# Start-up and first trips of the gated block: split weight-load semaphore, first layer norm staged over two trips, per-engine instruction order in the attention loop

A Trainium2 kernel in raw Bass, reviewed for correctness before it was run.

## The reference

~~~python
import numpy as np
import jax
import jax.numpy as jnp
def _softmax(x, axis=-1):
    return jax.nn.softmax(x, axis=axis)
def _gelu(x):
    return jax.nn.gelu(x, approximate=True)
def _silu(x):
    return jax.nn.silu(x)
def _sigmoid(x):
    return jax.nn.sigmoid(x)
def _layernorm(x, axis=-1, eps=1e-05):
    m = jnp.mean(x, axis=axis, keepdims=True)
    v = jnp.var(x, axis=axis, keepdims=True)
    return (x - m) / jnp.sqrt(v + eps)
def _scatter_add(tgt, idx, src, axis=0):
    return tgt.at[idx].add(src)
def _segment_sum(src, seg, n):
    return jax.ops.segment_sum(src, seg, n)
kernel_name = 'mk_flamingo_gated_d1_seqx_r8_5c1ed3'
def setup_inputs(seed: int=0):
    np.random.seed(seed)
    _w = jnp.asarray
    def _rec_inputs():
        import jax
        import jax.numpy as jnp
        _rk = jax.random.key(seed)
        x = -0.0002928 + 1 * jax.random.normal(jax.random.fold_in(_rk, 1), (32, 128, 128), jnp.float32)
        _lenS = 128 - jax.random.randint(jax.random.fold_in(_rk, 7), (32,), 0, max(1, 128 // 4) + 1, jnp.int32)
        _lenS2 = 128 - jax.random.randint(jax.random.fold_in(_rk, 8), (32,), 0, max(1, 128 // 4) + 1, jnp.int32)
        _ctx_1024P = jax.random.normal(jax.random.fold_in(_rk, 11), (32, 16, 128), jnp.float32)
        _ctx_1024c = jax.random.dirichlet(jax.random.fold_in(_rk, 511), 0.3 * jnp.ones((16,), jnp.float32), (32, 128))
        _ctx_1024t = jnp.einsum('bsk,bkd->bsd', _ctx_1024c, _ctx_1024P)
        _ctx_1024t = _ctx_1024t * jax.lax.rsqrt(jnp.mean(jnp.square(_ctx_1024t)) + 1e-12) * 0.953939
        ctx_1024 = -1.39393e-06 + 0.999914 * (_ctx_1024t + 0.3 * jax.random.normal(jax.random.fold_in(_rk, 611), (32, 128, 128), jnp.float32))
        _validS = jnp.arange(128)[None, :] < _lenS[:, None]
        _validS2 = jnp.arange(128)[None, :] < _lenS2[:, None]
        _causal = jnp.tril(jnp.ones((128, 128), dtype=bool))
        mask_BxSxS2_bk1 = jnp.broadcast_to(_validS2[:, None, :], (32, 128, 128))
        _g = jax.random.normal(jax.random.fold_in(_rk, 9001), (2, 1), jnp.float32)
        _g = jnp.sign(_g) * jnp.maximum(jnp.abs(_g), 1.0) + (_g == 0) * 1.0
        g_xattn = _g[0]
        g_ffn = _g[1]
        return (x, ctx_1024, mask_BxSxS2_bk1, g_xattn, g_ffn)
    x, ctx_1024, mask_BxSxS2_bk1, g_xattn, g_ffn = _rec_inputs()
    def _L0_xattn_setup():
        import jax, jax.numpy as jnp
        import numpy as np
        B, S, D, H = (2, 256, 128, 16)
        HD = D // H
        def _split_heads(x):
            b, s, _ = x.shape
            return x.reshape(b, s, H, HD).transpose(0, 2, 1, 3)
        key = jax.random.key(seed)
        ks = jax.random.split(key, 12)
        scale = 1.0 / np.sqrt(D)
        inp = {'query': jax.random.normal(ks[0], (B, S, D), jnp.float32), 'key': jax.random.normal(ks[1], (B, S, D), jnp.float32), 'value': jax.random.normal(ks[2], (B, S, D), jnp.float32), 'mask': jnp.broadcast_to(jnp.triu(jnp.ones((S, S), jnp.bool_), k=1), (B, S, S)), 'Wq': jax.random.normal(ks[3], (D, D), jnp.float32) * scale, 'bq': jnp.zeros((D,), jnp.float32), 'Wk': jax.random.normal(ks[4], (D, D), jnp.float32) * scale, 'bk': jnp.zeros((D,), jnp.float32), 'Wv': jax.random.normal(ks[5], (D, D), jnp.float32) * scale, 'bv': jnp.zeros((D,), jnp.float32), 'Wo': jax.random.normal(ks[6], (D, D), jnp.float32) * scale, 'bo': jnp.zeros((D,), jnp.float32)}
        return inp
    _L0_xattn_all = _L0_xattn_setup()
    _L0_xattn_in = {k: v for k, v in _L0_xattn_all.items() if k in ('Wq', 'bq', 'Wk', 'bk', 'Wv', 'bv', 'Wo', 'bo')}
    del _L0_xattn_all
    def _L0_ffn_setup():
        import jax, jax.numpy as jnp
        import numpy as np
        MAX_THRESHOLD = 0.125
        key = jax.random.key(seed)
        ks = jax.random.split(key, 5)
        B, S, D, FF, E = (2, 256, 128, 512, 8)
        sd = 1.0 / np.sqrt(D)
        sf = 1.0 / np.sqrt(FF)
        return {'inputs': jax.random.normal(ks[0], (B, S, D), dtype=jnp.float32), 'Wg': jax.random.normal(ks[1], (D, E), dtype=jnp.float32) * sd, 'bg': jnp.zeros((E,), dtype=jnp.float32), 'Wt': jax.random.normal(ks[2], (D, 1), dtype=jnp.float32) * sd, 'bt': jnp.zeros((1,), dtype=jnp.float32), 'W1': jax.random.normal(ks[3], (E, D, FF), dtype=jnp.float32) * sd, 'b1': jnp.zeros((E, FF), dtype=jnp.float32), 'W2': jax.random.normal(ks[4], (E, FF, D), dtype=jnp.float32) * sf, 'b2': jnp.zeros((E, D), dtype=jnp.float32)}
    _L0_ffn_all = _L0_ffn_setup()
    _L0_ffn_in = {k: v for k, v in _L0_ffn_all.items() if k in ('Wg', 'bg', 'Wt', 'bt', 'W1', 'b1', 'W2', 'b2')}
    del _L0_ffn_all
    return {'x': x, 'ctx_1024': ctx_1024, 'mask_BxSxS2_bk1': mask_BxSxS2_bk1, 'g_xattn': g_xattn, 'g_ffn': g_ffn, 'L0_xattn_Wq': _L0_xattn_in['Wq'], 'L0_xattn_bq': _L0_xattn_in['bq'], 'L0_xattn_Wk': _L0_xattn_in['Wk'], 'L0_xattn_bk': _L0_xattn_in['bk'], 'L0_xattn_Wv': _L0_xattn_in['Wv'], 'L0_xattn_bv': _L0_xattn_in['bv'], 'L0_xattn_Wo': _L0_xattn_in['Wo'], 'L0_xattn_bo': _L0_xattn_in['bo'], 'L0_ffn_Wg': _L0_ffn_in['Wg'], 'L0_ffn_bg': _L0_ffn_in['bg'], 'L0_ffn_Wt': _L0_ffn_in['Wt'], 'L0_ffn_bt': _L0_ffn_in['bt'], 'L0_ffn_W1': _L0_ffn_in['W1'], 'L0_ffn_b1': _L0_ffn_in['b1'], 'L0_ffn_W2': _L0_ffn_in['W2'], 'L0_ffn_b2': _L0_ffn_in['b2']}
def reference(x, ctx_1024, mask_BxSxS2_bk1, g_xattn, g_ffn, L0_xattn_Wq, L0_xattn_bq, L0_xattn_Wk, L0_xattn_bk, L0_xattn_Wv, L0_xattn_bv, L0_xattn_Wo, L0_xattn_bo, L0_ffn_Wg, L0_ffn_bg, L0_ffn_Wt, L0_ffn_bt, L0_ffn_W1, L0_ffn_b1, L0_ffn_W2, L0_ffn_b2):
    import jax
    import jax.numpy as jnp
    def _L0_xattn_ref(query, key, value, mask, Wq, bq, Wk, bk, Wv, bv, Wo, bo):
        import jax, jax.numpy as jnp
        import numpy as np
        B, S, D, H = (2, 256, 128, 16)
        HD = D // H
        def _split_heads(x):
            b, s, _ = x.shape
            return x.reshape(b, s, H, HD).transpose(0, 2, 1, 3)
        q = _split_heads(query @ Wq.T + bq)
        k = _split_heads(key @ Wk.T + bk)
        v = _split_heads(value @ Wv.T + bv)
        scores = jnp.einsum('bhqd,bhkd->bhqk', q, k) / jnp.sqrt(jnp.float32(HD))
        scores = jnp.where(mask[:, None, :, :], jnp.finfo(scores.dtype).min, scores)
        attn = jax.nn.softmax(scores, axis=-1)
        ctx = jnp.einsum('bhqk,bhkd->bhqd', attn, v)
        merged = ctx.transpose(0, 2, 1, 3).reshape(query.shape[0], -1, D)
        out = merged @ Wo.T + bo
        return out
    def _L0_ffn_ref(inputs, Wg, bg, Wt, bt, W1, b1, W2, b2):
        import jax, jax.numpy as jnp
        import numpy as np
        MAX_THRESHOLD = 0.125
        x = inputs.reshape(-1, inputs.shape[-1])
        gate = jax.nn.softmax(x @ Wg + bg, axis=-1)
        thr = jax.nn.sigmoid(x @ Wt + bt) * MAX_THRESHOLD
        adapted = gate - thr
        mask = (adapted >= 0).astype(x.dtype)
        w = adapted * mask
        s = jnp.sum(w, axis=-1, keepdims=True)
        s = jnp.where(s == 0, jnp.ones_like(s), s)
        w = w / s
        h = jax.nn.gelu(jnp.einsum('td,edf->etf', x, W1) + b1[:, None, :])
        eo = jnp.einsum('etf,efd->etd', h, W2) + b2[:, None, :]
        out = jnp.einsum('te,etd->td', w, eo)
        return out.reshape(inputs.shape)
    x = x + jnp.tanh(g_xattn[0]) * _L0_xattn_ref(_layernorm(x, axis=-1), ctx_1024, ctx_1024, mask_BxSxS2_bk1, L0_xattn_Wq, L0_xattn_bq, L0_xattn_Wk, L0_xattn_bk, L0_xattn_Wv, L0_xattn_bv, L0_xattn_Wo, L0_xattn_bo)
    x = x + jnp.tanh(g_ffn[0]) * _L0_ffn_ref(_layernorm(x, axis=-1), L0_ffn_Wg, L0_ffn_bg, L0_ffn_Wt, L0_ffn_bt, L0_ffn_W1, L0_ffn_b1, L0_ffn_W2, L0_ffn_b2)
    return x
_drawn_inputs = setup_inputs
def setup_inputs(seed=0):
    import zlib
    import numpy as np
    out = dict(_drawn_inputs(seed))
    spreads = {'L0_xattn_bq': (0.0, 0.363),
     'L0_xattn_bk': (0.0, 0.8),
     'L0_xattn_bv': (0.0, 0.1),
     'L0_xattn_bo': (0.0, 0.1),
     'L0_ffn_bg': (0.0, 0.365),
     'L0_ffn_b1': (0.0, 0.1),
     'L0_ffn_b2': (0.0, 0.1)}
    factors = {}
    for name, (base, spread) in spreads.items():
        noise = np.random.default_rng([zlib.crc32(name.encode()), seed]).standard_normal(out[name].shape)
        drawn = base * np.exp(spread * noise) if base else spread * noise
        out[name] = jnp.asarray(drawn.astype(out[name].dtype))
    for name, factor in factors.items():
        out[name] = (out[name] * factor).astype(out[name].dtype)
    return out
~~~

## The kernel before

This version passed the check below.

Parts that the change does not touch are left out, as marked.

~~~python
from contextlib import ExitStack
import concourse.bass as bass
from concourse import mybir
F32 = mybir.dt.float32
F32R = mybir.dt.float32r
BF16 = mybir.dt.bfloat16
U8 = mybir.dt.uint8
I32 = mybir.dt.int32
ALU = mybir.AluOpType
ACT = mybir.ActivationFunctionType
AX = mybir.AxisListType
P = 128
B, S, D = 32, 128, 128
H, HD = 16, 8
E, FF = 8, 512
TOK = B * S
GB = 2
GT = GB * S
NG = B // GB
SLABS, ROWS = 4, 4
COMBOS = 4
FC = FF // P
CH = E * FC
BT = 512
NB = TOK // BT
TPB = BT // P
LAG = 4
HBUF = 8
NGATE = E + 1
EPS = 1e-5
SCALE = float(HD) ** -0.5
MASKED = -(2.0 ** 126)
MAX_THRESHOLD = 0.125
NW = 2 * E
BANKS = [["merged", "p23", "x2T", "gate"],
         ["p01", "p67", "heads"],
         ["inputs", "wo", "p45", "v"]]
OF_CUR = {"heads"}
OF_PRV = {"merged", "wo", "x2T", "gate"}
# ... lines 40 to 58 left out
def gated_block(nc, a):
# ... lines 60 to 62 left out
    with ctx:
        def sb(name, shape, dt, stack=ctx):
            return stack.enter_context(nc.sbuf_tensor(name, shape, dt))
        def sem(name):
            return ctx.enter_context(nc.semaphore(name))
# ... lines 68 to 150 left out
        scores = psum_a.enter_context(nc.psum_tensor("scores", [P, 4, 512], F32))
        misc = psum_a.enter_context(nc.psum_tensor("misc", [P, 3, 512], F32))
        heads = psum_a.enter_context(nc.psum_tensor("heads", [P, GB, GT], F32))
        psum_a.close()
        psum_b = ExitStack()
        ps_h = psum_b.enter_context(nc.psum_tensor("ps_h", [P, 4, BT], F32))
        ps_w = psum_b.enter_context(nc.psum_tensor("ps_w", [P, BT], F32))
        ps_t = psum_b.enter_context(nc.psum_tensor("ps_t", [P, TPB, D], F32))
        ps_y = psum_b.enter_context(nc.psum_tensor("ps_y", [P, 2, BT], F32))
        psum_b.close()
        psum_g = ExitStack()
        ps_wT = psum_g.enter_context(nc.psum_tensor("ps_wT", [P, 4, 1024], BF16))
        psum_g.close()
        x_in = sem("x_in")
        x_rest_in = sem("x_rest_in")
        waited = sem("waited")
        wts_in = sem("wts_in")
        ctx_in = sem("ctx_in")
        mask_in = sem("mask_in")
        w_in = sem("w_in")
        sel_in = sem("sel_in")
        const_pool = sem("const_pool")
        const_act = sem("const_act")
        bias_low_done = sem("bias_low_done")
        qk_w_done = sem("qk_w_done")
        ln1_stats = sem("ln1_stats")
        ln1_aggr = sem("ln1_aggr")
        ln1_pool = sem("ln1_pool")
        ln1_done = sem("ln1_done")
        pad_done = sem("pad_done")
        xn_scaled = sem("xn_scaled")
        xn_done = sem("xn_done")
        high_done = sem("high_done")
        part_done = sem("part_done")
# ... lines 185 to 229 left out
        weighted_done = sem("weighted_done")
        added = sem("added")
        t_full = sem("t_full")
        t_read = sem("t_read")
        y_stored = sem("y_stored")
        block = ctx.enter_context(nc.Block())
        N_WTS = 14 * 16
        def settle(eng):
            eng.sem_inc(waited, 1)
        def misc_wait_full(eng, what, it):
            k = bank_of(what)
            eng.wait_ge(misc_full[k], fills(what, it))
        def misc_wait_read(eng, what, it):
            k = bank_of(what)
            eng.wait_ge(misc_read[k], fills(what, it))
        def misc_wait_free(eng, what, it):
            k = bank_of(what)
            n = fills(what, it)
            if not (isinstance(n, int) and n == 1):
                eng.wait_ge(misc_read[k], n - 1)
        def last_heads(it):
            prv, cur, nxt = it
            if nxt is None and cur is None:
                return fills("heads", (NG - 2, NG - 1, None))
            return fills("p01" if nxt is not None else "heads", it) - 1
        def wait_count(eng, s, n):
            if not (isinstance(n, int) and n <= 0):
                eng.wait_ge(s, n)
        def fill_of(group, b, s):
            return group * (GB * SLABS // 2) + (b * (SLABS // 2) + s // 2 + 1)
        def loop(eng, body):
# ... lines 261 to 267 left out
        def wait_spare_loads(eng):
            eng.wait_ge(ctx_in, 16 * (NG + 1))
            eng.wait_ge(mask_in, 16 * (NG + 1))
            eng.wait_ge(w_in, 16 * (NG + 1))
        def loop_b(eng, body):
            body(0)
            body(1)
            with eng.Fori(2, NB) as g:
                body(g)
        @block.sync
        def _(sp):
            ctx_v = a["ctx"].rearrange("(g b p) d -> g p b d", p=P, b=GB)
            mask_v = a["mask"].rearrange("(g b) q k -> g q b k", b=GB)
            sp.dma_start(x_all[:, 0:GB, :], a["x"][0:GB * S, :].rearrange("(b p) d -> p b d", p=P)).then_inc(x_in, 16)
            sp.dma_start(ident[:], a["ident"]).then_inc(wts_in, 16)
            sp.dma_start(ctx_sb[:], ctx_v[0]).then_inc(ctx_in, 16)
            sp.dma_start(mask_words[:], mask_v[0]).then_inc(mask_in, 16)
            sp.dma_start(wqk_raw[:, SLABS * P:], a["wqk"][:, SLABS * P:]).then_inc(wts_in, 16)
            sp.dma_start(wqk_raw[:, 0:SLABS * P], a["wqk"][:, 0:SLABS * P]).then_inc(wts_in, 16)
            sp.dma_start(bqk[:], a["bqk"]).then_inc(wts_in, 16)
            sp.dma_start(low_rows[:], a["low_rows"]).then_inc(wts_in, 16)
            sp.dma_start(wv_raw, a["wvT"]).then_inc(wts_in, 16)
            sp.dma_start(bv_row[:], a["bv"].partition_broadcast(P)).then_inc(wts_in, 16)
            sp.dma_start(gates[:], a["g"].partition_broadcast(P)).then_inc(wts_in, 16)
            sp.dma_start(bo_row[:], a["bo"].partition_broadcast(P)).then_inc(wts_in, 16)
            sp.dma_start(wo_sb[:], a["woT"]).then_inc(wts_in, 16)
            sp.dma_start(wg_sb[:], a["wg"]).then_inc(wts_in, 16)
            sp.dma_start(bg_row[:], a["bg"].partition_broadcast(P)).then_inc(wts_in, 16)
            sp.dma_start(b1_sb[:], a["b1"]).then_inc(wts_in, 16)
            sp.dma_start(b2_sb[:], a["b2"]).then_inc(wts_in, 16)
            sp.dma_start(w_raw[:], a["w_ffn"][0]).then_inc(w_in, 16)
            sp.dma_start(x_all[:, GB:, :], a["x"][GB * S:, :].rearrange("(b p) d -> p b d", p=P)).then_inc(x_rest_in, 16)
            def body(prv, cur, nxt):
                it = (prv, cur, nxt)
                if nxt is not None:
                    dyn = prv is not None and not isinstance(prv, int)
                    ahead = cur + 2 if dyn else nxt + 1
                    at = bass.ds(ahead, 1) if dyn else ahead
                    misc_wait_full(sp, "inputs", it)
                    settle(sp)
                    sp.dma_start(ctx_sb[:], ctx_v[at]).then_inc(ctx_in, 16)
                if cur is not None:
                    sp.wait_ge(maxT_done, cur + 1)
                    settle(sp)
                    for j in range(2):
                        sp.dma_start(q_masked[24 + j:25 + j, :, :, :].rearrange("p s r q -> p (s r) q").bitcast(F32),
                                     maxT[H * j:H * j + H, :].bitcast(F32)).then_inc(max_in, 16)
                if nxt is not None:
# ... lines 316 to 319 left out
                    if cur is not None:
                        sp.wait_ge(scoresN_full[1], fill_of(cur, GB - 1, SLABS - 1))
                        settle(sp)
                    else:
                        sp.wait_ge(pad_done, 2)
                    for r in range(ROWS):
                        rows = slice(32 * r, 32 * r + 32)
                        sp.dma_start(k_masked[rows, :, r, :].bitcast(F32), k_stack[rows, :, :].bitcast(F32)).then_inc(km_in, 16)
                    sp.wait_ge(wsplit_done, nxt + 1)
                    settle(sp)
# ... lines 330 to 334 left out
                    if cur is not None:
                        sp.wait_ge(scoresT_full[1], fill_of(cur, GB - 1, SLABS - 1))
                        settle(sp)
                    sp.dma_start(k_cur[:].bitcast(F32), k_stack[:].bitcast(F32)).then_inc(kcur_in, 16)
                    for r in range(ROWS):
                        rows = slice(32 * r, 32 * r + 24)
                        sp.dma_start(q_masked[rows, :, r, :].bitcast(F32), q_stack[rows, :, :].bitcast(F32)).then_inc(qm_in, 16)
                    sp.wait_ge(maskcur_done, nxt + 1)
                    settle(sp)
                    sp.dma_start(mask_words[:], mask_v[at]).then_inc(mask_in, 16)
            loop(sp, body)
            out_v = a["out"].rearrange("(g t p) d -> g p t d", p=P, t=TPB)
            with sp.Fori(0, NB) as g:
                sp.wait_ge(t_read, g + 1)
                settle(sp)
                sp.dma_start(out_v[g], y_out[:]).then_inc(y_stored, 16)
            sp.wait_ge(y_stored, 16 * NB)
        @block.gpsimd
        def _(pool):
            nc.gpsimd.memset(power[:], -0.5).then_inc(const_pool, 1)
            nc.gpsimd.memset(v_pad[:], 0.0).then_inc(const_pool, 1)
            pool.wait_ge(const_pool, 2)
            vv = v_pad[:].rearrange("p b (hh o) c -> p (b hh) o c", o=2)
            nc.gpsimd.memset(vv[:, :, 0, 8:16], 1.0).then_inc(const_pool, 1)
            nc.gpsimd.memset(vv[:, :, 1, 24:32], 1.0).then_inc(const_pool, 1)
            for n, (lo, hi) in enumerate(((0, GB), (GB, B))):
                pool.wait_ge(ln1_aggr, hi)
                nc.gpsimd.tensor_scalar(rstd[:, lo:hi], mean_var[:, lo:hi, 1], EPS, 1.0, ALU.add, ALU.mult).then_inc(ln1_pool, 1)
                pool.wait_ge(ln1_pool, 4 * n + 1)
                nc.gpsimd.tensor_tensor(rstd[:, lo:hi], rstd[:, lo:hi], power[:, lo:hi], ALU.pow).then_inc(ln1_pool, 1)
                pool.wait_ge(ln1_pool, 4 * n + 2)
                nc.gpsimd.tensor_tensor(shift[:, lo:hi], mean_var[:, lo:hi, 0], rstd[:, lo:hi], ALU.mult).then_inc(ln1_pool, 1)
                pool.wait_ge(ln1_pool, 4 * n + 3)
                nc.gpsimd.tensor_scalar(shift[:, lo:hi], shift[:, lo:hi], -1.0, 0.0, ALU.mult, ALU.add).then_inc(ln1_pool, 1)
                pool.wait_ge(ln1_pool, 4 * n + 4)
                if n == 0:
                    for b in range(GB):
                        nc.gpsimd.tensor_scalar(xn[:, b, :], x_all[:, b, :], rstd[:, b:b + 1], shift[:, b:b + 1],
                                                ALU.mult, ALU.add).then_inc(xn_done, 1)
                    pool.wait_ge(wts_in, N_WTS)
                    pool.wait_ge(qk_w_done, 1)
                    nc.gpsimd.tensor_scalar(bo_row[:], bo_row[:], tanh_g[:, 0:1], 0.0, ALU.mult, ALU.add).then_inc(const_pool, 1)
            def body(prv, cur, nxt):
                if nxt is not None:
                    if cur is not None:
                        last = {None: (None, None, 0), 0: (None, 0, 1)}.get(prv if prv is None or isinstance(prv, int) else "x")
                        k = bank_of("inputs")
                        pool.wait_ge(misc_full[k], fills("inputs", last) if last else (cur - 1) * len(BANKS[k]) + fills("inputs", (0, 0, 0)))
                        settle(pool)
                        ts = bass.ds(cur * GB + GB, GB)
                        nc.gpsimd.tensor_tensor(xn[:], x_all[:, ts, :], rstd[:, ts].unsqueeze(2).to_broadcast([P, GB, D]),
                                                ALU.mult).then_inc(xn_scaled, 1)
                        pool.wait_ge(xn_scaled, cur + 1)
                        settle(pool)
                        nc.gpsimd.tensor_tensor(xn[:], xn[:], shift[:, ts].unsqueeze(2).to_broadcast([P, GB, D]),
                                                ALU.add).then_inc(xn_done, GB)
                if nxt is not None:
                    if cur is not None:
                        pool.wait_ge(scoresN_full[1], fill_of(cur, GB - 1, SLABS - 1))
                        settle(pool)
                    pool.wait_ge(mask_in, 16 * nxt + 16)
                    settle(pool)
                    nc.gpsimd.tensor_copy(mask_nxt[:], mask_words[:].bitcast(U8)).then_inc(masknxt_done, 1)
                if cur is not None:
                    if prv is not None:
                        misc_wait_read(pool, "wo", (prv, cur, nxt))
                        settle(pool)
                    nc.gpsimd.tensor_tensor(x_biased[:], x_all[:, bass.ds(cur * GB, GB), :],
                                            bo_row[:].unsqueeze(1).to_broadcast([P, GB, D]), ALU.add).then_inc(biased_done, 1)
                if prv is not None:
                    pool.wait_ge(var2_done, prv + 1)
                    settle(pool)
                    nc.gpsimd.tensor_tensor(rstd2[:], rstd2[:], power[:, 0:GB], ALU.pow).then_inc(rstd2_done, 1)
                if nxt is not None:
                    pool.wait_ge(w_in, 16 * nxt + 16)
                    settle(pool)
                    nc.gpsimd.tensor_copy(w_high[:, bass.ds(nxt, 1), :], w_raw[:]).then_inc(wsplit_high, 1)
                    pool.wait_ge(wsplit_high, nxt + 1)
                    settle(pool)
                    nc.gpsimd.tensor_tensor(w_low[:, bass.ds(nxt, 1), :], w_raw[:],
                                            w_high[:, bass.ds(nxt, 1), :].bitcast(F32), ALU.subtract).then_inc(wsplit_done, 1)
                    if cur is not None:
                        pool.wait_ge(scoresT_full[1], fill_of(cur, GB - 1, SLABS - 1))
                        settle(pool)
                    nc.gpsimd.tensor_copy(mask_cur[:], mask_words[:].bitcast(U8)).then_inc(maskcur_done, 1)
                if prv is not None:
                    pool.wait_ge(x2high_done, prv + 1)
                    settle(pool)
                    nc.gpsimd.tensor_tensor(x2_low[:, bass.ds(prv * GT, GT)], x2T[:],
                                            x2_high[:, bass.ds(prv * GT, GT)].bitcast(F32), ALU.subtract).then_inc(x2low_done, 1)
            pool.wait_ge(const_pool, 5)
            loop(pool, body)
            wait_spare_loads(pool)
            pool.wait_ge(x2high_done, NG)
            nc.gpsimd.memset(expert_wT[:], 0.0).then_inc(wT_zeroed, 1)
            nc.gpsimd.dma_start(sel_words[:], a["sel"]).then_inc(sel_in, 16)
            pool.wait_ge(sel_in, 16)
            nc.gpsimd.tensor_copy(sel[:].rearrange("p e m -> p (e m)"), sel_words[:].bitcast(U8)).then_inc(sel_done, 1)
            def body_b(g):
                for e in range(1, E):
                    pool.wait_ge(weighted_done, g * E + (e + 1))
                    if e > 1:
                        pool.wait_ge(added, g * (E - 1) + (e - 1))
                    nc.gpsimd.tensor_tensor(yT[:], yT[:], weighted[:, e % 2, :], ALU.add).then_inc(added, 1)
            loop_b(pool, body_b)
        @block.scalar
        def _(act):
            act.wait_ge(wts_in, N_WTS)
            nc.scalar.activation(tanh_g[:], gates[:], ACT.Tanh).then_inc(qk_w_done, 1)
            nc.scalar.activation(wqk_high[:, SLABS * P:], wqk_raw[:, SLABS * P:], ACT.Copy).then_inc(qk_w_done, 1)
            nc.scalar.activation(wqk_high[:, 0:SLABS * P], wqk_raw[:, 0:SLABS * P], ACT.Copy).then_inc(qk_w_done, 1)
            nc.scalar.activation(wv_high[:], wv_raw, ACT.Copy).then_inc(qk_w_done, 1)
            nc.scalar.activation(ident_b[:], ident[:], ACT.Copy).then_inc(const_act, 1)
            nc.scalar.activation(masked_ident[:], ident[:], ACT.Copy, scale=MASKED).then_inc(const_act, 1)
            def exp_slab(cur, b, s):
                act.wait_ge(scoresT_full[s % 2], fill_of(cur, b, s))
                wait_count(act, pv_done[s // 2], cur * GB + b)
                nc.scalar.activation(probs[:, s // 2, (s % 2) * 4 * S:(s % 2 + 1) * 4 * S], scores[:, s % 2, :],
                                     ACT.Exp, scale=SCALE).then_inc(scoresT_read[s % 2], 1)
            def body(prv, cur, nxt):
                it = (prv, cur, nxt)
                def parts(i):
                    what = f"p{i}{i + 1}"
                    misc_wait_full(act, what, it)
                    if i >= SLABS:
                        misc_wait_read(act, f"p{i - 4}{i - 3}", it)
                    for k in range(2):
                        nc.scalar.activation(part[:, (i + k) % 4, :], misc[:, bank_of(what), k * GT:(k + 1) * GT], ACT.Identity,
                                             scale=low_rows[:, i + k:i + k + 1],
                                             bias=bqk_low[:, i + k:i + k + 1]).then_inc(part_done, 1)
                if nxt is not None:
                    misc_wait_full(act, "inputs", it)
                    nc.scalar.activation(inT_high[:], misc[:, bank_of("inputs"), :], ACT.Copy).then_inc(high_done, 1)
                if prv is not None:
                    misc_wait_full(act, "merged", it)
                    nc.scalar.activation(mergedT[:], misc[:, bank_of("merged"), 0:GT], ACT.Copy).then_inc(misc_read[0], 1)
                if cur is not None:
                    act.wait_ge(max_full, cur + 1)
                    wait_count(act, max_in, cur * 32)
                    nc.scalar.activation(maxT[:], heads[0:2 * H, 0, :], ACT.Copy).then_inc(maxT_done, 1)
                if nxt is not None:
                    if cur is None:
                        act.wait_ge(bias_low_done, 1)
                    parts(0)
                if nxt is not None:
                    parts(2)
                if nxt is not None:
                    parts(4)
                    parts(6)
                if cur is not None:
                    for b in range(GB):
                        for s in range(SLABS):
                            exp_slab(cur, b, s)
                if prv is not None:
                    misc_wait_full(act, "x2T", it)
                    wait_count(act, x2low_done, prv)
                    nc.scalar.activation(x2T[:], misc[:, bank_of("x2T"), 0:GT], ACT.Copy).then_inc(misc_read[0], 1)
                if prv is not None:
                    misc_wait_read(act, "x2T", it)
                    nc.scalar.activation(x2_high[:, bass.ds(prv * GT, GT)], x2T[:], ACT.Copy).then_inc(x2high_done, 1)
                if cur is not None:
                    act.wait_ge(pv_done[1], cur * GB + GB)
                    nc.scalar.activation(headsT[:], heads[:], ACT.Copy).then_inc(headsT_done, 1)
            loop(act, body)
            act.wait_ge(g_dve, 2)
            nc.scalar.activation(g_exp[:], g_exp[:], ACT.Exp).then_inc(g_act, 1)
            nc.scalar.activation(g_thr[:], logits[:, :, E], ACT.Exp, scale=-1.0).then_inc(g_act, 1)
            act.wait_ge(wT_zeroed, 1)
            for q in range(4):
                act.wait_ge(g_full, q + 1)
                nc.scalar.activation(expert_wT[0:3 * E, 1024 * q:1024 * (q + 1)], ps_wT[0:3 * E, q, :], ACT.Copy).then_inc(g_copied, 1)
            wait_spare_loads(act)
            def body_b(g):
                for j in range(CH):
                    e = j // FC
                    act.wait_ge(h_full, g * CH + (j + 1))
                    wait_count(act, low2_done, g * CH + (j - HBUF + 1))
                    nc.scalar.activation(h_sb[:, j % HBUF, :], ps_h[:, j % 4, :], ACT.Gelu_apprx_tanh,
                                         bias=b1_sb[:, j:j + 1]).then_inc(h_done, 1)
                    if j % FC == 2:
                        act.wait_ge(wrow_full, g * E + (e + 1))
                        wait_count(act, weighted_done, g * E + (e - 1))
                        nc.scalar.activation(w_row[:, e % 2, :], ps_w[:], ACT.Copy).then_inc(wrow_done, 1)
            loop_b(act, body_b)
        @block.vector
        def _(dve):
            def ln1(lo, hi):
                for t in range(lo, hi):
                    nc.vector.bn_stats(stats[:, t, :], x_all[:, t, :]).then_inc(ln1_stats, 1)
                for t in range(lo, hi):
                    dve.wait_ge(ln1_stats, t + 1)
                    nc.vector.bn_aggr(mean_var[:, t, :], stats[:, t, :]).then_inc(ln1_aggr, 1)
            nc.vector.memset(q_masked[:].bitcast(F32), 0.0).then_inc(pad_done, 1)
            nc.vector.memset(k_masked[:].bitcast(F32), 0.0).then_inc(pad_done, 1)
            dve.wait_ge(x_in, 16)
            ln1(0, GB)
            dve.wait_ge(wts_in, N_WTS)
            nc.vector.tensor_tensor(bqk_low[:], bqk[:], low_rows[:], ALU.mult).then_inc(bias_low_done, 1)
            dve.wait_ge(qk_w_done, 4)
            nc.vector.tensor_tensor(wqk_low[:], wqk_raw, wqk_high[:].bitcast(F32), ALU.subtract).then_inc(qk_w_done, 1)
            nc.vector.tensor_tensor(wv_low[:], wv_raw, wv_high[:].bitcast(F32), ALU.subtract).then_inc(qk_w_done, 1)
            def max_slab(group, b, s):
                dve.wait_ge(scoresN_full[s % 2], fill_of(group, b, s))
                nc.vector.tensor_reduce(neg_max[:, b, ROWS * s:ROWS * s + ROWS],
                                        scores[:, 2 + s % 2, :].rearrange("p (r k) -> p r k", k=S),
                                        AX.X, ALU.max, negate=True).then_inc(scoresN_read[s % 2], 1)
            def body(prv, cur, nxt):
                it = (prv, cur, nxt)
                def stacks(i):
                    k = bank_of(f"p{i}{i + 1}")
                    dve.wait_ge(part_done, nxt * (2 * SLABS) + (i + 2))
                    for j in (i, i + 1):
                        dst = (k_stack if j < SLABS else q_stack)[:, j % SLABS, :]
                        ins = nc.vector.scalar_tensor_tensor(dst, misc[:, k, (j - i) * GT:(j - i + 1) * GT], bqk[:, j:j + 1],
                                                             part[:, j % 4, :].bitcast(F32), ALU.add, ALU.subtract)
                    ins.then_inc(misc_read[k], 1)
                if nxt is not None:
                    dve.wait_ge(high_done, nxt + 1)
                    nc.vector.tensor_tensor(inT_low[:], misc[:, bank_of("inputs"), :], inT_high[:].bitcast(F32),
                                            ALU.subtract).then_inc(misc_read[2], 1)
                if cur is not None:
                    max_slab(cur, 1, 2)
                    max_slab(cur, 1, 3)
                    for u in range(2):
                        dve.wait_ge(scoresN_read[u], fill_of(cur, GB - 1, SLABS - 1))
                    nc.vector.tensor_copy(max_parts[:, :, 0:H], neg_max[:]).then_inc(maxhigh_done, 1)
                    dve.wait_ge(maxhigh_done, cur + 1)
                    nc.vector.tensor_tensor(max_parts[:, :, H:2 * H], neg_max[:], max_parts[:, :, 0:H].bitcast(F32), ALU.subtract).then_inc(max_done, 1)
                if prv is not None:
                    misc_wait_full(dve, "wo", it)
                    dve.wait_ge(biased_done, prv + 1)
                    nc.vector.scalar_tensor_tensor(x_all[:, bass.ds(prv * GB, GB), :].rearrange("p b d -> p (b d)"),
                                                   misc[:, bank_of("wo"), 0:GT], tanh_g[:, 0:1], x_biased[:].rearrange("p b d -> p (b d)"),
                                                   ALU.mult, ALU.add).then_inc(misc_read[2], 1)
                if nxt is not None:
                    wait_count(dve, km_in, nxt * (ROWS * 16))
                    wait_count(dve, kcur_in, nxt * 16)
                    wait_count(dve, qm_in, nxt * (ROWS * 16))
                    stacks(0)
                if prv is not None:
                    misc_wait_read(dve, "wo", it)
                    settle(dve)
                    for b in range(GB):
                        nc.vector.bn_stats(stats2[:, b, :], x_all[:, bass.ds(prv * GB + b, 1), :].rearrange("p b d -> p (b d)")).then_inc(stats2_done, 1)
                if nxt is not None:
                    stacks(2)
                if prv is not None:
                    second_norm_var(prv)
                if nxt is not None:
                    stacks(4)
                if prv is not None:
                    for b in range(GB):
                        dve.wait_ge(rstd2_done, prv + 1)
                        settle(dve)
                        t = bass.ds(prv * GB + b, 1)
                        nc.vector.tensor_scalar(x2n[:, b, :], x_all[:, t, :].rearrange("p b d -> p (b d)"),
                                                mean_var2[:, b, 0:1], rstd2[:, b:b + 1], ALU.subtract, ALU.mult).then_inc(x2n_done, 1)
                if nxt is not None:
                    stacks(6)
                    if cur is None:
                        dve.wait_ge(x_rest_in, 16)
                        ln1(GB, B)
                        dve.wait_ge(const_pool, 4)
                if nxt is not None:
                    for s in range(SLABS):
                        max_slab(nxt, 0, s)
                    misc_wait_full(dve, "v", it)
                    if cur is not None:
                        dve.wait_ge(pv_done[1], cur * GB + GB)
                    for b in range(GB):
                        dst = bass.AP(v_pad, b * H * 32, [[GB * H * 32, P], [64, H // 2], [48, 2], [1, HD]])
                        ins = nc.vector.tensor_tensor(dst, misc[:, bank_of("v"), b * D:(b + 1) * D].rearrange("p (h o d) -> p h o d", o=2, d=HD),
                                                      bv_row[:].rearrange("p (h o d) -> p h o d", o=2, d=HD), ALU.add)
                    ins.then_inc(misc_read[2], 1)
                    max_slab(nxt, 1, 0)
                    max_slab(nxt, 1, 1)
                if prv is not None:
                    misc_wait_full(dve, "gate", it)
                    nc.vector.tensor_tensor(logits[:, bass.ds(prv * GB, GB), :],
                                            misc[:, bank_of("gate"), 0:GB * NGATE].rearrange("p (b e) -> p b e", e=NGATE),
                                            bg_row[:].unsqueeze(1).to_broadcast([P, GB, NGATE]), ALU.add).then_inc(misc_read[0], 1)
                if cur is not None:
                    misc_wait_full(dve, "heads", it)
                    hv = misc[:, bank_of("heads"), :].rearrange("p (bh c) -> p bh c", c=16)
                    nc.vector.reciprocal(sums_r[:].unsqueeze(2), hv[:, :, 8:9]).then_inc(recip_done, 1)
                    dve.wait_ge(recip_done, cur + 1)
                    nc.vector.tensor_tensor(merged[:], hv[:, :, 0:HD], sums_r[:].unsqueeze(2).to_broadcast([P, GB * H, HD]),
                                            ALU.mult).then_inc(misc_read[1], 1)
            def second_norm_var(prv):
                for b in range(GB):
                    dve.wait_ge(stats2_done, prv * GB + (b + 1))
                    settle(dve)
                    nc.vector.bn_aggr(mean_var2[:, b, :], stats2[:, b, :]).then_inc(aggr2_done, 1)
                dve.wait_ge(aggr2_done, prv * GB + GB)
                nc.vector.tensor_scalar(rstd2[:], mean_var2[:, :, 1], EPS, None, ALU.add).then_inc(var2_done, 1)
            loop(dve, body)
            steps = [0]
# ... lines 632 to 636 left out
            V = nc.vector
# ... lines 638 to 659 left out
            def finish(g):
                dve.wait_ge(t_full, g + 1)
                wait_count(dve, y_stored, g * 16)
                V.tensor_tensor(y_out[:], ps_t[:], x_all[:, bass.ds(g * TPB, TPB), :], ALU.add).then_inc(t_read, 1)
            def combine(g, e):
                dve.wait_ge(w2_done, g * CH + FC * (e + 1))
# ... lines 666 to 673 left out
                V.scalar_tensor_tensor(dst, ps_y[:, e % 2, :], b2_sb[:, e:e + 1], w_row[:, e % 2, :],
                                       ALU.add, ALU.mult).then_inc(weighted_done, 1)
            def body_b(g):
                def high(j):
# ... lines 678 to 698 left out
        def _(pe):
            mm = nc.tensor.matmul
            def body(prv, cur, nxt):
# ... lines 702 to 722 left out
                if nxt is not None:
                    pe.wait_ge(ctx_in, nxt * 16 + 16)
                    pe.wait_ge(xn_done, nxt * GB + GB)
                    turn("inputs", lambda b: ctx_sb[:, b, :] if b < GB else xn[:, b - GB, :], 2 * GB)
                    if cur is None:
                        pe.wait_ge(qk_w_done, 6)
                if cur is not None:
                    natural(cur, 1, 2)
# ... lines 731 to 743 left out
                if cur is not None:
                    pe.wait_ge(max_done, cur + 1)
                    wait_count(pe, headsT_done, cur)
                    for b in range(GB):
                        ins = nc.tensor.transpose(heads[0:2 * H, 0, b * S:(b + 1) * S], max_parts[:, b, :].bitcast(F32), ident[:])
                    ins.then_inc(max_full, 1)
                if nxt is not None:
                    project(2)
                    project(4)
                    project(6)
                if cur is not None:
                    pe.wait_ge(kcur_in, cur * 16 + 16)
                    pe.wait_ge(qm_in, cur * (ROWS * 16) + ROWS * 16)
                    pe.wait_ge(max_in, cur * 32 + 32)
                    pe.wait_ge(maskcur_done, cur + 1)
                    for s in range(SLABS):
                        transposed(cur, 0, s)
# ... lines 761 to 768 left out
                if nxt is not None:
                    pe.wait_ge(km_in, nxt * (ROWS * 16) + ROWS * 16)
                    misc_wait_read(pe, "p45", it)
                    misc_wait_read(pe, "p67", it)
                    pe.wait_ge(masknxt_done, nxt + 1)
                    natural(nxt, 0, 0)
                if cur is not None:
# ... lines 776 to 814 left out
            def transposed(cur, b, s):
                wait_count(pe, scoresT_read[s % 2], fill_of(cur, b, s) - 1)
                dst = scores[:, s % 2, :].rearrange("p (r q) -> p r q", r=ROWS)
                mm(dst, k_cur[:, s, b * S:(b + 1) * S], q_masked[:, s, :, b * S:(b + 1) * S], start=True, stop=False)
                mm(dst, mask_cur[:, b, :], masked_ident[:].unsqueeze(1).to_broadcast([P, ROWS, P]),
                   start=False, stop=True).then_inc(scoresT_full[s % 2], 1)
            def natural(nxt, b, s):
                wait_count(pe, scoresN_read[s % 2], fill_of(nxt, b, s) - 1)
                dst = scores[:, 2 + s % 2, :].rearrange("p (r k) -> p r k", r=ROWS)
                mm(dst, q_stack[:, s, b * S:(b + 1) * S], k_masked[:, s, :, b * S:(b + 1) * S], start=True, stop=False)
                mm(dst, masked_ident[:], mask_nxt[:, b, :].unsqueeze(1).to_broadcast([P, ROWS, S]),
                   start=False, stop=True).then_inc(scoresN_full[s % 2], 1)
            def values(cur, b, k):
                for s in (2 * k, 2 * k + 1):
                    pe.wait_ge(scoresT_read[s % 2], fill_of(cur, b, s))
                if b == 0 and k == 0:
                    wait_count(pe, headsT_done, cur)
                for o in range(2):
                    for t in range(4):
                        hh = 2 * t + o
                        ins = mm(heads[32 * t:32 * t + 32, b, k * P:(k + 1) * P], v_pad[:, b, 8 * k + hh, :],
                                 probs[:, k, hh * S:(hh + 1) * S], start=(o == 0), stop=(o == 1))
                ins.then_inc(pv_done[k], 1)
            pe.wait_ge(wts_in, N_WTS)
            pe.wait_ge(const_act, 2)
            loop(pe, body)
            pe.wait_ge(g_dve, 20)
            for q in range(4):
                for k in range(8):
                    ins = nc.tensor.transpose(ps_wT[0:3 * E, q, k * P:(k + 1) * P], w_parts[:, 8 * q + k, :], ident_b[:])
# ... lines 845 to 888 left out
def kernel(**inputs):
# ... lines 890 to 934 left out
    for name, arr in arrays.items():
        arr = np.ascontiguousarray(arr)
        feed[f"in_{name}"] = arr
        aps[name] = nc.dram_tensor(f"in_{name}", arr.shape, mybir.dt.from_np(arr.dtype), kind="ExternalInput").ap()
    aps["out"] = nc.dram_tensor("out_y", (TOK, D), F32, kind="ExternalOutput").ap()
# ... lines 940 to 943 left out
~~~

## The change

The change shortens the start of the kernel. Weights needed for the first projections get their own semaphore, `wts_early_in`, and the rest are waited for later, before they are first used. The first layer norm covers four batches up front and handles the other 28 during the second trip, and clearing `k_masked` moves from the vector engine to GpSimd. In the loop body the first key-bias step is pulled forward on the scalar and vector engines, and GpSimd does the residual bias and second-norm power before the mask conversion.

~~~diff
--- before.py
+++ after.py
@@ -163,8 +163,9 @@
         psum_g.close()
         x_in = sem("x_in")
         x_rest_in = sem("x_rest_in")
         waited = sem("waited")
+        wts_early_in = sem("wts_early_in")
         wts_in = sem("wts_in")
         ctx_in = sem("ctx_in")
         mask_in = sem("mask_in")
         w_in = sem("w_in")
@@ -232,9 +233,10 @@
         t_full = sem("t_full")
         t_read = sem("t_read")
         y_stored = sem("y_stored")
         block = ctx.enter_context(nc.Block())
-        N_WTS = 14 * 16
+        N_WTS_EARLY = 7 * 16
+        N_WTS = 7 * 16
         def settle(eng):
             eng.sem_inc(waited, 1)
         def misc_wait_full(eng, what, it):
             k = bank_of(what)
@@ -277,27 +279,27 @@
         @block.sync
         def _(sp):
             ctx_v = a["ctx"].rearrange("(g b p) d -> g p b d", p=P, b=GB)
             mask_v = a["mask"].rearrange("(g b) q k -> g q b k", b=GB)
-            sp.dma_start(x_all[:, 0:GB, :], a["x"][0:GB * S, :].rearrange("(b p) d -> p b d", p=P)).then_inc(x_in, 16)
-            sp.dma_start(ident[:], a["ident"]).then_inc(wts_in, 16)
+            sp.dma_start(x_all[:, 0:2 * GB, :], a["x"][0:2 * GB * S, :].rearrange("(b p) d -> p b d", p=P)).then_inc(x_in, 16)
+            sp.dma_start(ident[:], a["ident"]).then_inc(wts_early_in, 16)
             sp.dma_start(ctx_sb[:], ctx_v[0]).then_inc(ctx_in, 16)
+            sp.dma_start(wqk_raw[:, SLABS * P:], a["wqk"][:, SLABS * P:]).then_inc(wts_early_in, 16)
+            sp.dma_start(wqk_raw[:, 0:SLABS * P], a["wqk"][:, 0:SLABS * P]).then_inc(wts_early_in, 16)
+            sp.dma_start(bqk[:], a["bqk"]).then_inc(wts_early_in, 16)
+            sp.dma_start(low_rows[:], a["low_rows"]).then_inc(wts_early_in, 16)
+            sp.dma_start(wv_raw, a["wvT"]).then_inc(wts_early_in, 16)
+            sp.dma_start(gates[:], a["g"].partition_broadcast(P)).then_inc(wts_early_in, 16)
             sp.dma_start(mask_words[:], mask_v[0]).then_inc(mask_in, 16)
-            sp.dma_start(wqk_raw[:, SLABS * P:], a["wqk"][:, SLABS * P:]).then_inc(wts_in, 16)
-            sp.dma_start(wqk_raw[:, 0:SLABS * P], a["wqk"][:, 0:SLABS * P]).then_inc(wts_in, 16)
-            sp.dma_start(bqk[:], a["bqk"]).then_inc(wts_in, 16)
-            sp.dma_start(low_rows[:], a["low_rows"]).then_inc(wts_in, 16)
-            sp.dma_start(wv_raw, a["wvT"]).then_inc(wts_in, 16)
             sp.dma_start(bv_row[:], a["bv"].partition_broadcast(P)).then_inc(wts_in, 16)
-            sp.dma_start(gates[:], a["g"].partition_broadcast(P)).then_inc(wts_in, 16)
             sp.dma_start(bo_row[:], a["bo"].partition_broadcast(P)).then_inc(wts_in, 16)
             sp.dma_start(wo_sb[:], a["woT"]).then_inc(wts_in, 16)
             sp.dma_start(wg_sb[:], a["wg"]).then_inc(wts_in, 16)
             sp.dma_start(bg_row[:], a["bg"].partition_broadcast(P)).then_inc(wts_in, 16)
             sp.dma_start(b1_sb[:], a["b1"]).then_inc(wts_in, 16)
             sp.dma_start(b2_sb[:], a["b2"]).then_inc(wts_in, 16)
             sp.dma_start(w_raw[:], a["w_ffn"][0]).then_inc(w_in, 16)
-            sp.dma_start(x_all[:, GB:, :], a["x"][GB * S:, :].rearrange("(b p) d -> p b d", p=P)).then_inc(x_rest_in, 16)
+            sp.dma_start(x_all[:, 2 * GB:, :], a["x"][2 * GB * S:, :].rearrange("(b p) d -> p b d", p=P)).then_inc(x_rest_in, 16)
             def body(prv, cur, nxt):
                 it = (prv, cur, nxt)
                 if nxt is not None:
                     dyn = prv is not None and not isinstance(prv, int)
@@ -356,9 +358,10 @@
             pool.wait_ge(const_pool, 2)
             vv = v_pad[:].rearrange("p b (hh o) c -> p (b hh) o c", o=2)
             nc.gpsimd.memset(vv[:, :, 0, 8:16], 1.0).then_inc(const_pool, 1)
             nc.gpsimd.memset(vv[:, :, 1, 24:32], 1.0).then_inc(const_pool, 1)
-            for n, (lo, hi) in enumerate(((0, GB), (GB, B))):
+            nc.gpsimd.memset(k_masked[:].bitcast(F32), 0.0).then_inc(pad_done, 1)
+            def first_norm(n, lo, hi):
                 pool.wait_ge(ln1_aggr, hi)
                 nc.gpsimd.tensor_scalar(rstd[:, lo:hi], mean_var[:, lo:hi, 1], EPS, 1.0, ALU.add, ALU.mult).then_inc(ln1_pool, 1)
                 pool.wait_ge(ln1_pool, 4 * n + 1)
                 nc.gpsimd.tensor_tensor(rstd[:, lo:hi], rstd[:, lo:hi], power[:, lo:hi], ALU.pow).then_inc(ln1_pool, 1)
@@ -366,15 +369,15 @@
                 nc.gpsimd.tensor_tensor(shift[:, lo:hi], mean_var[:, lo:hi, 0], rstd[:, lo:hi], ALU.mult).then_inc(ln1_pool, 1)
                 pool.wait_ge(ln1_pool, 4 * n + 3)
                 nc.gpsimd.tensor_scalar(shift[:, lo:hi], shift[:, lo:hi], -1.0, 0.0, ALU.mult, ALU.add).then_inc(ln1_pool, 1)
                 pool.wait_ge(ln1_pool, 4 * n + 4)
-                if n == 0:
-                    for b in range(GB):
-                        nc.gpsimd.tensor_scalar(xn[:, b, :], x_all[:, b, :], rstd[:, b:b + 1], shift[:, b:b + 1],
-                                                ALU.mult, ALU.add).then_inc(xn_done, 1)
-                    pool.wait_ge(wts_in, N_WTS)
-                    pool.wait_ge(qk_w_done, 1)
-                    nc.gpsimd.tensor_scalar(bo_row[:], bo_row[:], tanh_g[:, 0:1], 0.0, ALU.mult, ALU.add).then_inc(const_pool, 1)
+            first_norm(0, 0, 2 * GB)
+            for b in range(GB):
+                nc.gpsimd.tensor_scalar(xn[:, b, :], x_all[:, b, :], rstd[:, b:b + 1], shift[:, b:b + 1],
+                                        ALU.mult, ALU.add).then_inc(xn_done, 1)
+            pool.wait_ge(wts_in, N_WTS)
+            pool.wait_ge(qk_w_done, 1)
+            nc.gpsimd.tensor_scalar(bo_row[:], bo_row[:], tanh_g[:, 0:1], 0.0, ALU.mult, ALU.add).then_inc(const_pool, 1)
             def body(prv, cur, nxt):
                 if nxt is not None:
                     if cur is not None:
                         last = {None: (None, None, 0), 0: (None, 0, 1)}.get(prv if prv is None or isinstance(prv, int) else "x")
@@ -387,26 +390,25 @@
                         pool.wait_ge(xn_scaled, cur + 1)
                         settle(pool)
                         nc.gpsimd.tensor_tensor(xn[:], xn[:], shift[:, ts].unsqueeze(2).to_broadcast([P, GB, D]),
                                                 ALU.add).then_inc(xn_done, GB)
+                if cur is not None:
+                    if prv is not None:
+                        misc_wait_read(pool, "wo", (prv, cur, nxt))
+                        settle(pool)
+                    nc.gpsimd.tensor_tensor(x_biased[:], x_all[:, bass.ds(cur * GB, GB), :],
+                                            bo_row[:].unsqueeze(1).to_broadcast([P, GB, D]), ALU.add).then_inc(biased_done, 1)
+                if prv is not None:
+                    pool.wait_ge(var2_done, prv + 1)
+                    settle(pool)
+                    nc.gpsimd.tensor_tensor(rstd2[:], rstd2[:], power[:, 0:GB], ALU.pow).then_inc(rstd2_done, 1)
                 if nxt is not None:
                     if cur is not None:
                         pool.wait_ge(scoresN_full[1], fill_of(cur, GB - 1, SLABS - 1))
                         settle(pool)
                     pool.wait_ge(mask_in, 16 * nxt + 16)
                     settle(pool)
                     nc.gpsimd.tensor_copy(mask_nxt[:], mask_words[:].bitcast(U8)).then_inc(masknxt_done, 1)
-                if cur is not None:
-                    if prv is not None:
-                        misc_wait_read(pool, "wo", (prv, cur, nxt))
-                        settle(pool)
-                    nc.gpsimd.tensor_tensor(x_biased[:], x_all[:, bass.ds(cur * GB, GB), :],
-                                            bo_row[:].unsqueeze(1).to_broadcast([P, GB, D]), ALU.add).then_inc(biased_done, 1)
-                if prv is not None:
-                    pool.wait_ge(var2_done, prv + 1)
-                    settle(pool)
-                    nc.gpsimd.tensor_tensor(rstd2[:], rstd2[:], power[:, 0:GB], ALU.pow).then_inc(rstd2_done, 1)
-                if nxt is not None:
                     pool.wait_ge(w_in, 16 * nxt + 16)
                     settle(pool)
                     nc.gpsimd.tensor_copy(w_high[:, bass.ds(nxt, 1), :], w_raw[:]).then_inc(wsplit_high, 1)
                     pool.wait_ge(wsplit_high, nxt + 1)
@@ -416,8 +418,10 @@
                     if cur is not None:
                         pool.wait_ge(scoresT_full[1], fill_of(cur, GB - 1, SLABS - 1))
                         settle(pool)
                     nc.gpsimd.tensor_copy(mask_cur[:], mask_words[:].bitcast(U8)).then_inc(maskcur_done, 1)
+                if cur is not None and prv is None:
+                    first_norm(1, 2 * GB, B)
                 if prv is not None:
                     pool.wait_ge(x2high_done, prv + 1)
                     settle(pool)
                     nc.gpsimd.tensor_tensor(x2_low[:, bass.ds(prv * GT, GT)], x2T[:],
@@ -438,9 +442,9 @@
                     nc.gpsimd.tensor_tensor(yT[:], yT[:], weighted[:, e % 2, :], ALU.add).then_inc(added, 1)
             loop_b(pool, body_b)
         @block.scalar
         def _(act):
-            act.wait_ge(wts_in, N_WTS)
+            act.wait_ge(wts_early_in, N_WTS_EARLY)
             nc.scalar.activation(tanh_g[:], gates[:], ACT.Tanh).then_inc(qk_w_done, 1)
             nc.scalar.activation(wqk_high[:, SLABS * P:], wqk_raw[:, SLABS * P:], ACT.Copy).then_inc(qk_w_done, 1)
             nc.scalar.activation(wqk_high[:, 0:SLABS * P], wqk_raw[:, 0:SLABS * P], ACT.Copy).then_inc(qk_w_done, 1)
             nc.scalar.activation(wv_high[:], wv_raw, ACT.Copy).then_inc(qk_w_done, 1)
@@ -467,16 +471,16 @@
                     nc.scalar.activation(inT_high[:], misc[:, bank_of("inputs"), :], ACT.Copy).then_inc(high_done, 1)
                 if prv is not None:
                     misc_wait_full(act, "merged", it)
                     nc.scalar.activation(mergedT[:], misc[:, bank_of("merged"), 0:GT], ACT.Copy).then_inc(misc_read[0], 1)
+                if nxt is not None:
+                    if cur is None:
+                        act.wait_ge(bias_low_done, 1)
+                    parts(0)
                 if cur is not None:
                     act.wait_ge(max_full, cur + 1)
                     wait_count(act, max_in, cur * 32)
                     nc.scalar.activation(maxT[:], heads[0:2 * H, 0, :], ACT.Copy).then_inc(maxT_done, 1)
-                if nxt is not None:
-                    if cur is None:
-                        act.wait_ge(bias_low_done, 1)
-                    parts(0)
                 if nxt is not None:
                     parts(2)
                 if nxt is not None:
                     parts(4)
@@ -503,8 +507,9 @@
             for q in range(4):
                 act.wait_ge(g_full, q + 1)
                 nc.scalar.activation(expert_wT[0:3 * E, 1024 * q:1024 * (q + 1)], ps_wT[0:3 * E, q, :], ACT.Copy).then_inc(g_copied, 1)
             wait_spare_loads(act)
+            act.wait_ge(wts_in, N_WTS)
             def body_b(g):
                 for j in range(CH):
                     e = j // FC
                     act.wait_ge(h_full, g * CH + (j + 1))
@@ -523,13 +528,12 @@
                     nc.vector.bn_stats(stats[:, t, :], x_all[:, t, :]).then_inc(ln1_stats, 1)
                 for t in range(lo, hi):
                     dve.wait_ge(ln1_stats, t + 1)
                     nc.vector.bn_aggr(mean_var[:, t, :], stats[:, t, :]).then_inc(ln1_aggr, 1)
+            dve.wait_ge(x_in, 16)
+            ln1(0, 2 * GB)
             nc.vector.memset(q_masked[:].bitcast(F32), 0.0).then_inc(pad_done, 1)
-            nc.vector.memset(k_masked[:].bitcast(F32), 0.0).then_inc(pad_done, 1)
-            dve.wait_ge(x_in, 16)
-            ln1(0, GB)
-            dve.wait_ge(wts_in, N_WTS)
+            dve.wait_ge(wts_early_in, N_WTS_EARLY)
             nc.vector.tensor_tensor(bqk_low[:], bqk[:], low_rows[:], ALU.mult).then_inc(bias_low_done, 1)
             dve.wait_ge(qk_w_done, 4)
             nc.vector.tensor_tensor(wqk_low[:], wqk_raw, wqk_high[:].bitcast(F32), ALU.subtract).then_inc(qk_w_done, 1)
             nc.vector.tensor_tensor(wv_low[:], wv_raw, wv_high[:].bitcast(F32), ALU.subtract).then_inc(qk_w_done, 1)
@@ -559,20 +563,19 @@
                         dve.wait_ge(scoresN_read[u], fill_of(cur, GB - 1, SLABS - 1))
                     nc.vector.tensor_copy(max_parts[:, :, 0:H], neg_max[:]).then_inc(maxhigh_done, 1)
                     dve.wait_ge(maxhigh_done, cur + 1)
                     nc.vector.tensor_tensor(max_parts[:, :, H:2 * H], neg_max[:], max_parts[:, :, 0:H].bitcast(F32), ALU.subtract).then_inc(max_done, 1)
+                if nxt is not None:
+                    wait_count(dve, km_in, nxt * (ROWS * 16))
+                    wait_count(dve, kcur_in, nxt * 16)
+                    wait_count(dve, qm_in, nxt * (ROWS * 16))
+                    stacks(0)
                 if prv is not None:
                     misc_wait_full(dve, "wo", it)
                     dve.wait_ge(biased_done, prv + 1)
                     nc.vector.scalar_tensor_tensor(x_all[:, bass.ds(prv * GB, GB), :].rearrange("p b d -> p (b d)"),
                                                    misc[:, bank_of("wo"), 0:GT], tanh_g[:, 0:1], x_biased[:].rearrange("p b d -> p (b d)"),
                                                    ALU.mult, ALU.add).then_inc(misc_read[2], 1)
-                if nxt is not None:
-                    wait_count(dve, km_in, nxt * (ROWS * 16))
-                    wait_count(dve, kcur_in, nxt * 16)
-                    wait_count(dve, qm_in, nxt * (ROWS * 16))
-                    stacks(0)
-                if prv is not None:
                     misc_wait_read(dve, "wo", it)
                     settle(dve)
                     for b in range(GB):
                         nc.vector.bn_stats(stats2[:, b, :], x_all[:, bass.ds(prv * GB + b, 1), :].rearrange("p b d -> p (b d)")).then_inc(stats2_done, 1)
@@ -591,11 +594,13 @@
                                                 mean_var2[:, b, 0:1], rstd2[:, b:b + 1], ALU.subtract, ALU.mult).then_inc(x2n_done, 1)
                 if nxt is not None:
                     stacks(6)
                     if cur is None:
+                        dve.wait_ge(wts_in, N_WTS)
+                        dve.wait_ge(const_pool, 4)
+                    elif prv is None:
                         dve.wait_ge(x_rest_in, 16)
-                        ln1(GB, B)
-                        dve.wait_ge(const_pool, 4)
+                        ln1(2 * GB, B)
                 if nxt is not None:
                     for s in range(SLABS):
                         max_slab(nxt, 0, s)
                     misc_wait_full(dve, "v", it)
@@ -750,8 +755,10 @@
                 if nxt is not None:
                     project(2)
                     project(4)
                     project(6)
+                    if cur is None:
+                        pe.wait_ge(wts_in, N_WTS)
                 if cur is not None:
                     pe.wait_ge(kcur_in, cur * 16 + 16)
                     pe.wait_ge(qm_in, cur * (ROWS * 16) + ROWS * 16)
                     pe.wait_ge(max_in, cur * 32 + 32)
@@ -834,9 +841,9 @@
                         hh = 2 * t + o
                         ins = mm(heads[32 * t:32 * t + 32, b, k * P:(k + 1) * P], v_pad[:, b, 8 * k + hh, :],
                                  probs[:, k, hh * S:(hh + 1) * S], start=(o == 0), stop=(o == 1))
                 ins.then_inc(pv_done[k], 1)
-            pe.wait_ge(wts_in, N_WTS)
+            pe.wait_ge(wts_early_in, N_WTS_EARLY)
             pe.wait_ge(const_act, 2)
             loop(pe, body)
             pe.wait_ge(g_dve, 20)
             for q in range(4):
~~~

## The check

The check is the build for the chip, then a run in the instruction-level simulator with its race detector on. The run must end, and the outputs must be finite and agree with the reference within bounds. The ways it can end:

A. it passes
B. a data race: two accesses to the same memory (SBUF, PSUM or DRAM) that nothing orders, a PSUM bank conflict among them
C. a semaphore race: a wait that different increments can meet, or an increment or clear that is not ordered with a wait and can change what the wait sees
D. deadlock or hang: instructions wait on each other for ever, whether the build finds the cycle, the simulator stops, or the run times out
E. NaN or inf turns up in an output or on the way
F. wrong values: finite, but they differ from the reference by more than the check allows
G. a read of memory that was never written or still holds another tile's data, or an access out of bounds
H. the build refuses the kernel: no space, an operand or instruction that the hardware rules do not allow, or a check of the builder such as low-precision accumulation
I. the chip stops the program with an error

## The review, before the run

Trips appear to run (None,None,0), (None,0,1), (0,1,2), a dynamic loop, then two drain trips. The `last = {None: ..., 0: ...}` table supports this. The loop helper itself is not shown.

**Weight semaphores.** Early loads are ident, two halves of wqk, bqk, low_rows, wv and gates: 7 × 16 = 112. Late loads are bv, bo, wo, wg, bg, b1 and b2: again 112. Both waits ask for the full total, so no partial count is ambiguous.

Late consumers:
- `bo_row`: GpSimd waits `wts_in` first.
- `bv_row`, `bg_row`, `b2_sb`: the vector engine waits in trip 0, before the first `bv_row` add.
- `wo_sb`, `wg_sb`: the tensor engine waits in trip 0 after `project(6)`; their first use needs `prv`, which is trip 2.
- `b1_sb`: the scalar engine waits just before `body_b`.

Early consumers (scalar, vector, tensor) wait `wts_early_in`. GpSimd gets `tanh_g` through `qk_w_done >= 1`, which follows the scalar engine's early wait. Safe.

**`pad_done`.** It now has one increment from the vector engine (`q_masked`) and one from GpSimd (`k_masked`), which are unordered. The only visible wait is `sp.wait_ge(pad_done, 2)`, the total, so both must have arrived. The `k_masked` and `q_masked` DMAs follow it in SP order. The tensor engine also waits `masknxt_done`, a later GpSimd increment, before reading `k_masked`.

**Staged first norm.** `x_in` now covers batches 0–3, and `ln1(0, 4)` raises `ln1_aggr` to 4, which `first_norm(0, 0, 4)` awaits. Trip 0 uses `rstd` 0–1. Trip 1 uses `ts` = 2..4, already available. Trip 2 needs 4..6, which `first_norm(1, 4, 32)` supplies at the end of trip 1.

Its `ln1_pool` waits run 5 to 8, continuing from 4. The vector engine's `elif prv is None` and GpSimd's `cur is not None and prv is None` select the same trip. GpSimd first touches `x_all[4:]` in trip 2, after `ln1_aggr >= 32`, which implies `x_rest_in`. `ln1` on the vector engine waits only on that DMA and itself, and no wait in front of it on the vector engine needs GpSimd work behind `first_norm(1, 2 * GB, B)`, so GpSimd waiting for it closes no cycle.

**GpSimd order.** `mask_nxt` now sits behind `var2_done`. The vector engine reaches `var2_done` after `stacks(2)`, which needs `project(2)` and `parts(2)`. The tensor engine needs `masknxt_done` only at `natural(nxt, 0, 0)`, behind its waits on the p45 and p67 reads, which already follow `var2_done` on the vector engine. `x_biased` is overwritten only after `misc_wait_read(pool, "wo", ...)`. In trip 1 it is fresh.

**Scalar and vector order.** `parts(0)` now precedes `maxT`. The tensor engine's max transpose needs `max_done` and the previous `headsT_done`, neither produced by `maxT`. `project(0)` must lie in the hidden stretch before that transpose, and in either order `parts(0)` waits on nothing `maxT` supplies.

`stacks(0)` before `wo` waits on `km_in`, `kcur_in` and `qm_in` counts from the previous trip only. Vector-engine reads of bank 2 stay inputs, wo, p45, v; bank 1 stays p01, p67, heads; bank 0 is untouched. `misc_read` counts therefore keep their meaning.

`part` slots 0 and 1 are safe. The p01 fill waits for the preceding bank-1 read, which is after the previous `stacks(4)` on the vector engine. `k_stack` slabs 0–1 are rewritten after their DMAs finish.

**PSUM.** The vector engine reads p01 only after both `part_done` increments, so it does not share the bank with the scalar engine. `maxT` reads the separate `heads` bank behind `max_full`.

**Build and numerics.** One semaphore is added; the core has 256, of which some are reserved. The GpSimd memset uses the same fp32 view as before. Arithmetic is unchanged.

**Least trusted place.** `stats` and `mean_var` now live into trip 1. If the hidden SBUF layout overlays them with a buffer first written in trip 1, that would race. Nothing shown suggests it: `stats2` and `mean_var2` are separate, and `stats` is only 768 bytes per partition if it holds six fp32 per batch.

Chances: A 87%, B 4%, C 2%, D 3%, E 1%, F 1%, G 1%, H 1%, I 0%.

Forecast: A.

## The result

The version passed the check.

## Which parts matter

Each of these was run through the same check:

- the change without its part at lines 507 to 563 (from `def body_b(g):`) of the kernel before: failed with a data race ("RaceCondition: Single-core race (core 0) / WRITE(k_masked) without proper synchronization with prior op WRITE(k_masked) which is DVE instruction #2, but this WRITE is only synchronized with DVE instructions through #0. / Prior Instruction I-1294 : DVE Memset out=[dt.float32@k_masked_set:[[4096, 128], [1, 4096]]] mode=Const constant=0  update:S[pad_done]++1")

## Why

The version passed. One partial run narrows one place. The rest is argued from the code and is consistent with the pass.

**Clearing `k_masked`.** The change deletes the vector engine's memset and adds GpSimd's `nc.gpsimd.memset(k_masked[:].bitcast(F32), 0.0).then_inc(pad_done, 1)`. With the part at lines 507 to 563 left out, the vector engine's memset stays. The run then stopped with a data race between two writes of `k_masked`.

The tool names the earlier write, a DVE memset that increments `pad_done`, but not the later one. The later one fits GpSimd's memset: the only wait in front of it is `pool.wait_ge(const_pool, 2)`, on GpSimd's own work, so nothing there follows the vector engine. In the full version a single engine clears the buffer.

The count matters too. The full version gives two `pad_done` increments, one per buffer, and SP's `sp.wait_ge(pad_done, 2)` asks for both. Their order does not matter. With both `k_masked` memsets kept there would be three increments, and a wait for two would no longer ask for all of them. Whether SP's earlier waits would still cover the third is not shown; the run reported only the write race.

**Split weight loads.** Seven loads raise `wts_early_in` and seven raise `wts_in`, 112 each, and each wait asks for the whole 112. SP issues all fourteen before its loop with no wait between them, so holding a late consumer back cannot stop the loads. The vector engine reads `bv_row` only after `dve.wait_ge(wts_in, N_WTS)`, and the scalar engine waits before the FFN loop that uses `b1_sb`. GpSimd waits before it scales `bo_row`. The vector engine's wait is not the only cover for its `bv_row` read: `max_slab(nxt, 0, s)` stands before that read and waits for `natural(nxt, 0, 0)`, which the tensor engine issues after its own `wts_in` wait in trip 0.

**First norm in two stages.** `ln1(0, 2 * GB)` makes four `ln1_aggr` increments, which `first_norm(0, 0, 2 * GB)` needs. Group 0 uses batches 0 and 1. The trip with `cur` 0 prepares group 1, `ts` = 2 to 3, whose `rstd` and `shift` are already computed. The trip with `cur` 1 is the first to need batch 4, and `first_norm(1, 2 * GB, B)` stands at the end of the trip before. Its `ln1_pool` waits of 5 to 8 continue from 4.

In code order, the vector engine's `ln1(2 * GB, B)` follows `stacks(6)` in that trip, and GpSimd's wait stands near the end of the same trip. GpSimd waits for the vector engine there, while `ln1` itself waits only on `x_rest_in` and its own statistics. Preparing only two batches first would leave group 1 without `rstd` and `shift` (not run).

**Reordered loop body.** `stacks(0)` now precedes the `wo` read on the vector engine, but they raise different counters: `misc_read[1]` and `misc_read[2]`. Within bank 2 the reads are still inputs, wo, p45, v, so the `fills` counts keep their meaning. On the scalar engine, `parts(0)` raises `part_done`, not `misc_read`, so moving it ahead of the `maxT` copy shifts no bank count.

On GpSimd, the mask copy now follows `pool.wait_ge(var2_done, prv + 1)`. In vector-engine order `var2_done` comes before `stacks(4)` and `stacks(6)`. In tensor-engine order the p45 and p67 read waits come before the `masknxt_done` wait. The holder of `var2_done` is therefore not behind the tensor engine's wait on the mask.

**Not settled.** No run isolates the semaphore split, the second stage of the norm, or the scalar and GpSimd reorderings. The left-out part also held other edits, so its failure speaks only for the double clear of `k_masked`.

## On a chip

The pass does not show that the start became faster: GpSimd's memset of `k_masked` can run beside vector-engine work, and the Trainium skill's SBUF page says the two engines share a port pair as an exclusive lock, held for a whole instruction. Whether they block each other here on the chip is not run.

## The review in hindsight

The forecast was right. The deciding step was on `pad_done`: "The only visible wait is `sp.wait_ge(pad_done, 2)`, the total, so both must have arrived." It paired each increment with its buffer and engine, and so saw that unordered increments are harmless when the wait asks for all of them.

The step leans on the deletion of the vector engine's memset of `k_masked`, which the review mentions only through its count of one increment per engine. The partial run shows how much hangs on it: with that memset kept, the two clears race. The review could have said outright that no second clear remains.

The place it trusted least, a possible overlay of `stats` and `mean_var`, drew no report from the race detector.

## What to carry to other kernels

When an initialising write moves from one engine to another, check that the old write is gone and that the new engine has no unordered rival. Here keeping both clears raced at once. Recount the shared semaphore as well: a wait for the total does not depend on the order of the increments, and an extra increment turns it into a wait that a subset can meet. A DMA semaphore that is split is best waited for at its full count, since the Trainium skill's DMA page says an intermediate value does not tell which bytes have landed.
